# A change to a kernel

A Trainium2 kernel in raw Bass. Each change is traced through the code before it is run; then its result is given, and at the end why.

## The inputs

The reference program's inputs, by name, type and shape:

~~~text
L0_attn_x: float32 [4, 1024, 256]
L0_attn_conv_w: float32 [256, 1, 4]
L0_attn_conv_b: float32 [256]
L0_attn_Win: float32 [256, 80]
L0_attn_b_in: float32 [80]
L0_attn_Wout: float32 [16, 256]
L0_attn_b_out: float32 [256]
L0_attn_A_log: float32 [16]
L0_ffn_gate_w: float32 [8, 256]
L0_ffn_gate_b: float32 [8]
L0_ffn_w1: float32 [8, 256, 1024]
L0_ffn_b1: float32 [8, 1024]
L0_ffn_w2: float32 [8, 1024, 256]
L0_ffn_b2: float32 [8, 256]
L1_attn_a: float32 [64, 64]
L1_attn_b: float32 [64, 64]
L1_attn_c: float32 [64, 64]
L1_ffn_w_gate: float32 [704, 256]
L1_ffn_w_up: float32 [704, 256]
L1_ffn_w_down: float32 [256, 704]
~~~

## The kernel

This version passes the check below. Parts that the changes do not touch are left out, as marked.

~~~python
from contextlib import ExitStack
import concourse.bass as bass
from concourse import mybir
F32 = mybir.dt.float32
I32 = mybir.dt.int32
U32 = mybir.dt.uint32
ALU = mybir.AluOpType
ACT = mybir.ActivationFunctionType
AX_X = mybir.AxisListType.X
P = 128
B, L, D = 4, 1024, 256
TB = L // P
NT = B * TB
KT = D // P
LN_EPS = 1e-5
# ... lines 16 to 21 stand in the diff
SLOT_TILES = 2 * NT + E - 1
TAB = SLOT_TILES + 2
# ... lines 24 to 26 left out
NK, KD = 64, 64
CH = D // NK
UNITS = 2 * NT
# ... lines 30 to 36 stand in the diff
SHIFTS = 3
CARRY = TB - 1
# ... lines 39 to 46 left out
A_EPS = 1e-4
def build(nc, x, conv_w, conv_b, Win, b_in, Wout, b_out, A_log, gate_w, gate_b, w1, b1, w2, b2,
          ka, kb, kc, w_gate, w_up, w_down, out):
    ctx = ExitStack()
    with ctx:
# ... lines 52 to 57 left out
        k_rows = nc.dram_tensor("k_rows", [NK, 2 * P], F32, kind="Internal").ap()
        o_rows = nc.dram_tensor("o_rows", [NK, KD + P], F32, kind="Internal").ap()
        t_rows = nc.dram_tensor("t_rows", [P, NK, P], F32, kind="Internal").ap()
        w_rows = nc.dram_tensor("w_rows", [NK, P, KD], F32, kind="Internal").ap()
        v_rows = nc.dram_tensor("v_rows", [SHIFTS, NK, KD, KD], F32, kind="Internal").ap()
        x_tiles = x.rearrange("b (j p) d -> p (b j) d", p=P)
# ... lines 64 to 72 left out
        W2 = sb("W2", [P, E * HT * D])
        R = sb("R", [P, R_SIZE])
        X = sb("X", [P, NT, D])
        ident = sb("ident", [P, P])
# ... lines 77 to 79 left out
        rstd = sb("rstd", [P, NT])
        minus = sb("minus", [P, NT])
        stats = sb("stats", [P, 4, 6])
        neghalf = sb("neghalf", [P, 4])
        kac = sb("kac", [P, 2, KD])
# ... lines 85 to 91 left out
        def carve(region, at, *shape):
            n = 1
            for s in shape:
                n *= s
            v = region[:, at[0]:at[0] + n]
            at[0] += n
            if len(shape) > 1:
                names = "abcdef"[:len(shape)]
                v = v.rearrange("p (" + " ".join(names) + ") -> p " + " ".join(names),
                                **dict(zip(names, shape)))
            return v
        at = [0]
        Xf = X[:, :, :].rearrange("p i d -> p (i d)")
# ... lines 105 to 109 left out
        wq_w, wq_m = carve(Xf, at, FI), carve(Xf, at, FI)
        kprod = carve(Xf, [at[0] - 2 * FI], 8, KD)
        wq_max = carve(Xf, at, FI // FB)
# ... lines 113 to 120 stand in the diff
        s_na, s_e, s_l, s_dA, s_Ab, s_Q, s_t1, s_t2 = [carve(W2, at, NT, NS) for _ in range(8)]
        at = [0]
        scanA = carve(R, at, L)
        scanC = carve(R, at, L)
        winr = carve(R, at, KT, 5 * NS)
        w48b = carve(R, at, KT, PROJ)
        cw = carve(R, at, KT, TAPS)
        cb = carve(R, at, KT)
        binr = carve(R, at, 5 * NS)
        bin48 = carve(R, at, PROJ)
        alog = carve(R, at, NS)
        a_exp = carve(R, at, NS)
        a_neg = carve(R, at, NS)
        a_small = carve(R, at, NS)
        a_safe = carve(R, at, NS)
        a_inv = carve(R, at, NS)
        a_mask = carve(R, at, NS).bitcast(I32)
        woR = carve(R, at, D)
        gwr = carve(R, at, D)
        gwT = carve(R, at, KT, E)
# ... lines 141 to 147 stand in the diff
        kanorm = carve(R, at, KD)
        kmask = carve(R, at, 1)
        zero_rows = carve(R, at, D)
        before = carve(R, at, P)
# ... lines 152 to 154 left out
        at = [shared]
        r_p, r_t, r_oh1, r_oh2, r_p2, r_M, r_exc, r_slot = [carve(R, at, NT * E) for _ in range(8)]
# ... lines 157 to 176 left out
        T0 = R[:, 0:NK * P].rearrange("p (h n) -> p h n", h=NK)
        at = [0]
        G = carve(W1, at, NK, KD)
        assert at[0] <= W1_CUR
        at = [W1_CUR]
        vw = carve(W1, at, VROWS, KD + 1)
        at = [W1_CUR]
        wgu = [carve(W1, at, FT, D) for _ in range(2)]
        wdn = carve(W1, at, KT, FI)
        Vm = [V_first] + [carve(W1, at, PAIRS, KD) for _ in range(SHIFTS - 1)]
        O = carve(W1, at, PAIRS, P)
        at = [W1_CUR]
# ... lines 189 to 201 left out
        nb3, nb4 = [[carve(W1, at, 1) for _ in range(2)] for _ in range(2)]
        st3, st4 = carve(W1, at, 6), carve(W1, at, 6)
        assert at[0] <= O_AT
# ... lines 205 to 211 stand in the diff
        def bank(k):
            return psum[k // 2][:, k % 2, :]
        S = {}
        def s(name):
            if name not in S:
                S[name] = sem(name)
            return S[name]
        block = ctx.enter_context(nc.Block())
        ACT_CREDITS = ("hT_ready", "hT_ready")
        PE_CREDITS = ("y_done", "y_done", "down_done")
# ... lines 222 to 234 stand in the diff
                sp.dma_start(X[:, 4 * g:4 * g + 4, :], x_tiles[:, 4 * g:4 * g + 4, :]).then_inc(s(f"x_in{g}"), 16)
            sp.dma_start(vw[NK:P, 0, 1:], kb).then_inc(s("late_in"), 16)
# ... lines 237 to 243 stand in the diff
                sp.dma_start(woR[32 * b:32 * b + NS, :], Wout).then_inc(s("wo_in"), 16)
                sp.dma_start(woR[32 * b + NS:32 * b + NS + 1, :],
                             b_out.rearrange("(a n) -> a n", a=1)).then_inc(s("wo_in"), 16)
            sp.wait_ge(s("rows_zero"), 1)
            sp.dma_start(x1_rows[DUMMY:DUMMY + P, 0:D], zero_rows).then_inc(s("x1_stored"), 16)
# ... lines 249 to 257 stand in the diff
            for g in range(NT // 4):
                sp.wait_ge(s("x1_ready"), g + 1)
# ... lines 260 to 266 stand in the diff
            def expert_up(t, k, first=False):
                e = sp.value_load(tile_expert[0:1, bass.ds(t, 1)], min_val=0, max_val=E - 1)
                rows = w1[bass.ds(e, 1)].rearrange("a (k p) n -> p (a k) n", p=P)
# ... lines 270 to 272 left out
            sp.wait_ge(s("experts_ready"), 1)
# ... lines 274 to 286 stand in the diff
                             bass.AP(tensor=o_rows.tensor, offset=(2 * lo + par) * (KD + P) + 1,
                                     ap=[[1, KD], [2 * (KD + P), n], [1, P]])).then_inc(s("operators_in"), 16)
            def load_carry(m, par, lo):
                n = PAIRS // 2
                sp.dma_start(Vm[m][par * KD:(par + 1) * KD, lo:lo + n, :],
# ... lines 292 to 299 stand in the diff
            for t in range(2, SLOT_TILES):
# ... lines 301 to 304 left out
                if t == 20:
                    sp.wait_ge(s("v_step"), 2 * half)
                    store_w(half).then_inc(s("w_stored1"), 16)
                    sp.dma_start(v_rows[0], vw[0:NK, half:P, 1:]).then_inc(s("v_stored0"), 16)
                    sp.wait_ge(s("kk_done"), P // 8)
                    sp.dma_start(k_rows[:, P:2 * P], kk[NK:P, :]).then_inc(s("k_stored"), 16)
                    sp.dma_start(o_rows[:, KD:KD + P], kk[0:NK, :]).then_inc(s("k_stored"), 16)
                if t == 24:
# ... lines 313 to 322 stand in the diff
                    load_out(1, (t - 33) * 4)
                if t == 31:
                    sp.wait_ge(s("v_step"), 4 * half)
                    sp.dma_start(v_rows[1], vw[0:NK, half:P, 1:]).then_inc(s("v_stored1"), 16)
                if 41 <= t < 45:
                    load_carry(0, (t - 41) // 2, (t - 41) % 2 * (PAIRS // 2))
                if t == 50:
                    sp.wait_ge(s("v_step"), 8 * half)
                    sp.dma_start(v_rows[2], vw[0:NK, half:P, 1:]).then_inc(s("v_stored2"), 16)
# ... lines 332 to 342 left out
                    sp.dma_start(wdn, w_down.rearrange("(r p) n -> p r n", p=P)).then_inc(s("wq_in"), 16)
# ... lines 344 to 357 stand in the diff
                sp.dma_start(out_tiles[:, bass.ds(i, 1), :], X[:, bass.ds(i, 1), :]).then_inc(s("stored"), 16)
            sp.wait_ge(s("stored"), 16 * NT)
        @block.gpsimd
# ... lines 361 to 373 stand in the diff
                           allow_small_or_imprecise_dtypes=True).then_inc(s("pool_consts"), 1)
            nc.gpsimd.memset(neghalf[:, :], -0.5).then_inc(s("pool_consts"), 1)
            nc.gpsimd.memset(kones, 1.0).then_inc(s("pool_consts"), 1)
            nc.gpsimd.memset(vw[:, :, 0:1], 0.0).then_inc(s("pool_consts"), 1)
            nc.gpsimd.memset(woR, 0.0).then_inc(s("wo_zero"), 1)
            nc.gpsimd.memset(ABC.rearrange("p a b c d -> p (a b c d)"), 0.0).then_inc(s("pool_step"), 1)
            pool.wait_ge(s("pool_step"), 3)
            nc.gpsimd.memset(ABC[:, 1, :, :, NS:NS + 1], 1.0).then_inc(s("abc_ones"), 1)
            nc.gpsimd.memset(ABC[:, 2, :, :, NS:NS + 1], 1.0).then_inc(s("abc_ones"), 1)
# ... lines 383 to 454 left out
            def link(ins):
                steps["n"] += 1
                ins.then_inc(s("pool_link"), 1)
                pool.wait_ge(s("pool_link"), steps["base"] + steps["n"])
# ... lines 459 to 507 left out
        @block.scalar
# ... lines 509 to 531 stand in the diff
            nc.scalar.activation(s_l, s_e, ACT.Ln, bias=1.0).then_inc(s("soft_log"), 1)
            act.wait_ge(s("dA_ready"), 1)
            nc.scalar.activation(s_Ab, s_dA, ACT.Exp).then_inc(s("Abar_ready"), 1)
# ... lines 535 to 564 stand in the diff
            acts = [u for u in range(UNITS) if LO_OF[u % 8] == "act"]
            for n, u in enumerate(acts):
                if u >= LO_BUFS:
                    act.wait_ge(s("hot_used"), u - LO_BUFS + 1)
                nc.scalar.activation(hot_lo[u % LO_BUFS], iota[:, :], ACT.Square,
                                     bias=r_nlo[:, u % 2, u // 2:u // 2 + 1]).then_inc(s("act_square"), 1)
# ... lines 571 to 618 left out
            for k in range(KT):
# ... lines 620 to 622 left out
                nc.scalar.copy(wdnT[:, 0:FT - 1, k * P:(k + 1) * P], src[:, 0:FT - 1, :])
                nc.scalar.copy(wdnT[0:FLAST, FT - 1, k * P:(k + 1) * P], src[0:FLAST, FT - 1, :]).then_inc(s("wqT_ready"), 1)
            for g in range(NT // 4):
# ... lines 626 to 634 stand in the diff
            def gate_silu(i):
# ... lines 636 to 681 left out
        @block.tensor
# ... lines 683 to 691 stand in the diff
                        pe.wait_ge(s(f"x_in{(b * TB + 2 * jj) // 4}"), 16)
                    n = b * (TB // 2) + jj
                    if n >= 2:
                        pe.wait_ge(s("xT_ready"), n - 1)
                    for k in range(KT):
                        for j in range(2):
                            last = nc.tensor.transpose(bank(jj % 2)[:, 256 * k + P * j:256 * k + P * j + P],
                                                       X[:, b * TB + 2 * jj + j, k * P:(k + 1) * P], ident[:, :])
                    last.then_inc(s("x_transposed"), 1)
            def project(b):
                pe.wait_ge(s("convolved"), b + 1)
                if b == 0:
                    pe.wait_ge(s("w48_ready"), 1)
                if b >= 2:
                    pe.wait_ge(s("proj_read"), b - 1)
# ... lines 707 to 725 stand in the diff
            for kind in range(3):
                for j in range(TB):
                    last = nc.tensor.transpose(bank(2 * kind + j // 4)[:, P * (j % 4):P * (j % 4) + P],
                                               ABC[:, kind, j, :, :].rearrange("p b n -> p (b n)"), ident[:, :])
# ... lines 730 to 736 stand in the diff
                for i in range(4 * g, 4 * g + 4):
                    b, j = i // TB, i % TB
                    last = nc.tensor.matmul(psum[g % 2][:, (i % 4) // 2, 256 * (i % 2):256 * (i % 2) + 256],
# ... lines 740 to 778 stand in the diff
            count = {"pool": 0, "act": 0, "dve": 0}
            for u in range(UNITS):
                lo = LO_OF[u % 8]
                count[lo] += 1
                if lo == "pool":
                    pe.wait_ge(s("pool_lo"), count[lo])
                elif lo == "act":
                    pe.wait_ge(s("act_lo"), count[lo])
# ... lines 787 to 862 left out
            X4 = Xf.rearrange("p (b j d) -> p b j d", b=B, j=TB)
# ... lines 864 to 907 stand in the diff
            pe.wait_ge(s("wqT_ready"), n)
            pe.wait_ge(s("x2_ready"), NT // 4)
            pe.wait_ge(s("x2_ready_too"), NT // 4)
# ... lines 911 to 924 stand in the diff
                if not isinstance(i, int) or i:
# ... lines 926 to 988 left out
        def _(dve):
# ... lines 990 to 992 left out
            def link(ins):
                chain[0] += 1
                ins.then_inc(s(scope["sem"]), 1)
                dve.wait_ge(s(scope["sem"]), scope["base"] + chain[0])
# ... lines 997 to 999 left out
            V.tensor_copy(ksum[:, 3:4], ksum[:, 0:1]).then_inc(s("ksum_ready"), 1)
# ... lines 1001 to 1008 left out
            V.tensor_scalar(w48b[:, :, NS:], w48b[:, :, NS:], 0.5, None, ALU.mult).then_inc(s("w48_ready"), 1)
            link(V.reciprocal(ksum[:, 1:2], ksum[:, 0:1]))
# ... lines 1011 to 1033 stand in the diff
                            last.then_inc(s("tap_added"), 1)
                            if k == KT - 1:
                                dve.wait_ge(s("tap_added"), KT * ((TAPS - 2) * b + tap))
                last.then_inc(s("convolved"), 1)
            def proj_out(b):
                dve.wait_ge(s("proj_done"), b + 1)
# ... lines 1040 to 1049 stand in the diff
            bcA = lambda v: v.unsqueeze(1).broadcast_to([P, NT, NS])
# ... lines 1051 to 1053 left out
            V.tensor_copy(perm(2), tiles(proj[:, :, 2 * NS:])).then_inc(s("abc_ready"), 1)
            dve.wait_ge(s("soft_log"), 1)
            link(V.scalar_tensor_tensor(out=s_t1, in0=delta, scalar=0.0, in1=s_l, op0=ALU.max, op1=ALU.add))
            V.tensor_tensor(s_dA, s_t1, bcA(a_neg), ALU.mult).then_inc(s("dA_ready"), 1)
# ... lines 1058 to 1065 left out
            V.tensor_tensor(perm(1), tiles(s_Q), tiles(proj[:, :, NS:2 * NS]), ALU.mult).then_inc(s("abc_ready"), 1)
            dve.wait_ge(s("scanA_ready"), 2)
            dve.wait_ge(s("abc_transposed"), 4)
            link(V.tensor_tensor_scan(scanC, scanA, psum[1][:, :, :].rearrange("p a n -> p (a n)"), 0.0, ALU.mult, ALU.add))
            dve.wait_ge(s("abc_transposed"), 6)
# ... lines 1071 to 1079 stand in the diff
                link(last)
# ... lines 1081 to 1083 left out
                V.tensor_scalar(ve[:, 4 * g:4 * g + 4], mv[:, 4 * g:4 * g + 4, 1], LN_EPS, None, ALU.add).then_inc(s(done), 1)
            def ln1_in(g):
                dve.wait_ge(s("y1_done"), g + 1)
                xs = X[:, 4 * g:4 * g + 4, :].rearrange("p i d -> p (i d)")
# ... lines 1088 to 1092 left out
                ln1_in(g)
# ... lines 1094 to 1102 stand in the diff
            link(V.tensor_reduce(r_red[:, 1, :], te(r_t), AX_X, ALU.add))
            link(V.reciprocal(r_red[:, 1, :], r_red[:, 1, :]))
            V.tensor_tensor(te(r_p), te(r_t), bt(r_red[:, 1, :]), ALU.mult).then_inc(s("probs_ready"), 1)
# ... lines 1106 to 1188 left out
            def quantize(dst, src, n, w):
# ... lines 1190 to 1201 left out
                link(V.tensor_tensor(ww, ww, mm, ALU.add))
                link(V.tensor_tensor(ww, ww, mm, ALU.subtract))
# ... lines 1204 to 1210 stand in the diff
                    taps(t)
# ... lines 1212 to 1229 left out
            for g in range(NT // 4):
                ln2_in(g)
# ... lines 1232 to 1245 stand in the diff
                return Xf[:, bass.ds(i * D, D)] if not isinstance(i, int) else Xf[:, i * D:(i + 1) * D]
# ... lines 1247 to 1252 left out
            def after(n):
                dve.wait_ge(s(scope["sem"]), scope["base"] + n)
# ... lines 1255 to 1374 left out
~~~

## The check

Each version is built for the chip and then run in the instruction-level simulator with its race detector on. The run must end, and the outputs must be finite and agree with the reference within bounds. A version can fail by a data race, a semaphore race, a deadlock, NaN or inf, wrong values, a read of memory that it has not written, or a refusal by the build. The simulator fills memory that was never written with NaN and refuses most reads of bytes that still belong to an earlier tile. The race detector takes semaphore waits and drains, with what follows from them, as order. Queue order serves between TensorE's matmuls and transposes, except in the row-tile case below; on another engine it does not order a compute instruction's write after an earlier compute instruction's read, whatever the distance. It also counts as data races, when nothing orders them, two engines on one PSUM bank and 32-partition quadrant, reads included; two matmuls from different row tiles of one tiling mode into one bank and quadrant; and two Pool instructions in which different Q7 cores both read or both write the same 16 partitions, the cores being counted from each operand's start partition. A wait on an engine's compute instruction covers its earlier compute instructions. Most reads of SBUF or PSUM bytes last written under another tensor's name are refused, padding included.

## Change 1, to the kernel above

~~~diff
--- before.py
+++ after.py
@@ -16,6 +16,7 @@
 NS = 16
 TAPS = 4
 PROJ = 3 * NS
+XC = 3
 E = 8
 H = 1024
 HT = H // P
@@ -30,7 +31,7 @@
 LO_BUFS = 32
 LO_OF = ("pool", "act", "dve", "dve", "pool", "act", "dve", "dve")
 PAIRS = NK // 2
-QUAD = 4
+QUAD = 8
 BATCHES = PAIRS // QUAD
 VROWS = P
 VLAST = 511
@@ -113,8 +114,8 @@
         wq_scale, wq_inv = [kk[:, k * (FI // FB):(k + 1) * (FI // FB)] for k in range(2)]
         assert at[0] <= NT * D
         at = [0]
-        xT = carve(W2, at, 2, KT, L + 4)
-        xc = carve(W2, at, 2, KT, L)
+        xT = carve(W2, at, B, KT, L + 4)
+        xc = carve(W2, at, XC, KT, L)
         proj = carve(W2, at, NT, PROJ)
         assert at[0] <= E * HT * D
         at = [0]
@@ -141,7 +142,8 @@
         gbr = carve(R, at, E)
         b1r = carve(R, at, P)
         x1T = carve(R, at, 4, KT, P)
-        lgT = [scanA[:, 0:4 * P], scanA[:, 4 * P:]]
+        woT = scanA[:, 0:KT * P].rearrange("p (k n) -> p k n", k=KT)
+        woG, gsum = winr[:, 0, 0:E], winr[:, 1, 0:E]
         kar = carve(R, at, KD)
         ksum = carve(R, at, 8)
         kones = carve(R, at, P)
@@ -205,7 +207,7 @@
         at = [0]
         wguT = [carve(W2, at, KT, FI) for _ in range(2)]
         wdnT = carve(W2, at, FT, D)
-        carried = [[carve(W2, at, QUAD, B, CARRY, CH) for _ in range(2)] for _ in range(SHIFTS + 1)]
+        carried = [[carve(W2, at, 2, QUAD // 2, B, CARRY, CH) for _ in range(2)] for _ in range(SHIFTS + 1)]
         assert at[0] <= E * HT * D
         psum = [ctx.enter_context(nc.psum_tensor(f"bank{k}", [P, 2, 512], F32)) for k in range(4)]
         w1_cur = [W1[:, k * KT * H:(k + 1) * KT * H].rearrange("p (k n) -> p k n", k=KT) for k in range(2)]
@@ -222,13 +224,14 @@
         DVE_CREDITS = ("y_biased", "v_step")
         @block.sync
         def _(sp):
+            sp.dma_start(X[:, 0:4, :], x_tiles[:, 0:4, :]).then_inc(s("x_in0"), 16)
             sp.dma_start(cw, conv_w.rearrange("(k p) o t -> p k (o t)", p=P)).then_inc(s("consts_in"), 16)
             sp.dma_start(cb, conv_b.rearrange("(k p) -> p k", p=P), allow_slow_non_contiguous=True).then_inc(s("consts_in"), 16)
-            sp.dma_start(X[:, 0:4, :], x_tiles[:, 0:4, :]).then_inc(s("x_in0"), 16)
             for k in range(KT):
                 sp.dma_start(winr[:, k, :], Win[k * P:(k + 1) * P, :]).then_inc(s("consts_in"), 16)
             sp.dma_start(binr, b_in.rearrange("(a n) -> a n", a=1).broadcast_to([P, 5 * NS])).then_inc(s("consts_in"), 16)
             sp.dma_start(alog, A_log.rearrange("(a n) -> a n", a=1).broadcast_to([P, NS])).then_inc(s("consts_in"), 16)
+            sp.dma_start(gwr[0:E, :], gate_w).then_inc(s("gw_in"), 16)
             for k in range(2):
                 sp.dma_start(kar[k * NK:(k + 1) * NK, :], ka).then_inc(s("consts_in"), 16)
             for g in range(1, NT // 4):
@@ -237,7 +240,6 @@
             for k in range(2):
                 sp.dma_start(kac[k * NK:(k + 1) * NK, 1, :], kc).then_inc(s("late_in"), 16)
             sp.dma_start(gbr, gate_b.rearrange("(a n) -> a n", a=1).broadcast_to([P, E])).then_inc(s("late_in"), 16)
-            sp.dma_start(gwr[0:E, :], gate_w).then_inc(s("late_in"), 16)
             sp.dma_start(b1r[0:E * HT, :], b1.rearrange("e (q p) -> (e q) p", p=P)).then_inc(s("late_in"), 16)
             sp.wait_ge(s("wo_zero"), 1)
             for b in range(B):
@@ -249,9 +251,10 @@
             sp.dma_start(x1_rows[DUMMY:DUMMY + P, D:D + E], zero_rows[:, 0:E]).then_inc(s("x1_stored"), 16)
             sp.dma_start(x2_rows[DUMMY:DUMMY + P, :], zero_rows).then_inc(s("x1_stored"), 16)
             sp.dma_start(k_rows[:, 0:P], zero_rows[0:NK, 0:P]).then_inc(s("k_stored"), 16)
-            sp.wait_ge(s("late_in"), 16 * 6)
+            sp.wait_ge(s("late_in"), 16 * 5)
             sp.dma_start(o_rows[:, 0:KD], kac[0:NK, 1, :]).then_inc(s("k_stored"), 16)
             sp.wait_ge(s("abc_ready"), 3)
+            sp.wait_ge(s("logits_x"), B)
             for e in range(E):
                 sp.dma_start(W2[:, e * HT * D:(e + 1) * HT * D].rearrange("p (k n) -> p k n", k=HT),
                              w2[e].rearrange("(k p) n -> p k n", p=P)).then_inc(s("w2_in"), 16)
@@ -260,7 +263,6 @@
                 sp.dma_start(x1_tiles[:, 4 * g:4 * g + 4, :], X[:, 4 * g:4 * g + 4, :]).then_inc(s("x1_stored"), 16)
                 sp.dma_start(x2_tiles[:, 4 * g:4 * g + 4, :], X[:, 4 * g:4 * g + 4, :]).then_inc(s("x1_stored"), 16)
             sp.wait_ge(s("x1_stored"), 16 * (3 + 2 * (NT // 4)))
-            sp.wait_ge(s("x1_transposed"), NT // 4)
             sp.dma_start(B2, b2.rearrange("(a e) n -> a (e n)", a=1).broadcast_to([P, E * D])).then_inc(s("b2_in"), 16)
             sp.wait_ge(s("probs_ready"), 1)
             sp.dma_start(p1_tiles, r_p.rearrange("p (t e) -> p t e", e=E), allow_slow_non_contiguous=True).then_inc(s("p1_stored"), 16)
@@ -274,13 +276,13 @@
             for t in range(2):
                 expert_up(t, t, first=True)
             def turn_direct(n):
-                sp.dma_start(t_rows[:, 8 * n:8 * n + 8, :].rearrange("p h n -> h p n"),
-                             bass.AP(tensor=k_rows.tensor, offset=8 * n * 2 * P + P, ap=[[2 * P, 8], [-1, P], [1, P]])
+                sp.dma_start(t_rows[:, 2 * QUAD * n:2 * QUAD * (n + 1), :].rearrange("p h n -> h p n"),
+                             bass.AP(tensor=k_rows.tensor, offset=2 * QUAD * n * 2 * P + P, ap=[[2 * P, 2 * QUAD], [-1, P], [1, P]])
                              ).then_inc(s(f"t_stored{n}"), 16)
             half = VROWS // 2
             def load_direct(n):
                 sp.wait_ge(s(f"t_stored{n}"), 16)
-                sp.dma_start(T0[:, 8 * n:8 * n + 8, :], t_rows[:, 8 * n:8 * n + 8, :]).then_inc(s("operators_in"), 16)
+                sp.dma_start(T0[:, 2 * QUAD * n:2 * QUAD * (n + 1), :], t_rows[:, 2 * QUAD * n:2 * QUAD * (n + 1), :]).then_inc(s("operators_in"), 16)
             def load_out(par, lo):
                 n = PAIRS // 2
                 sp.dma_start(O[par * KD:(par + 1) * KD, lo:lo + n, :],
@@ -292,8 +294,8 @@
                              bass.AP(tensor=v_rows.tensor, offset=(m * NK + 2 * lo + par) * KD * KD,
                                      ap=[[KD, KD], [2 * KD * KD, n], [1, KD]])).then_inc(s("operators_in"), 16)
             def load_in(n):
-                sp.dma_start(G[:, 8 * n:8 * n + 8, :],
-                             w_rows[8 * n:8 * n + 8, :, :].rearrange("h t p -> t h p")).then_inc(s(f"g_in{n}"), 16)
+                sp.dma_start(G[:, 2 * QUAD * n:2 * QUAD * (n + 1), :],
+                             w_rows[2 * QUAD * n:2 * QUAD * (n + 1), :, :].rearrange("h t p -> t h p")).then_inc(s(f"g_in{n}"), 16)
             def store_w(lo):
                 return sp.dma_start(bass.AP(tensor=w_rows.tensor, offset=(P - 1 - lo) * KD,
                                             ap=[[P * KD, NK], [-KD, half], [1, KD]]), vw[NK:P, lo:lo + half, 1:])
@@ -313,10 +315,10 @@
                     sp.wait_ge(s("p1_stored"), 16)
                     sp.wait_ge(s("k_stored"), 16 * 4)
                     sp.wait_ge(s("v_stored0"), 16)
-                if 24 <= t < 40 and t % 2 == 0:
-                    turn_direct((t - 24) // 2)
-                if 26 <= t < 42 and t % 2 == 0:
-                    load_direct((t - 26) // 2)
+                if 24 <= t < 40 and t % 4 == 0:
+                    turn_direct((t - 24) // 4)
+                if 26 <= t < 42 and t % 4 == 2:
+                    load_direct((t - 26) // 4)
                 if t in (25, 29):
                     load_out(0, (t - 25) * 4)
                 if t in (33, 37):
@@ -344,14 +346,13 @@
                 if 56 <= t < 64:
                     load_carry(1 + (t - 56) // 4, (t - 56) // 2 % 2, (t - 56) % 2 * (PAIRS // 2))
             sp.wait_ge(s("h_done"), 2 * SLOT_TILES)
-            for n in range(2):
-                load_in(n)
+            load_in(0)
             sp.wait_ge(s("wq_ready"), 2 * FT + 2 * KT)
             sp.wait_ge(s("scattered0"), 16 * (SLOT_TILES // 2 + 1))
             sp.wait_ge(s("scattered1"), 16 * (SLOT_TILES // 2))
             for g in range(NT // 4):
                 sp.dma_start(X[:, 4 * g:4 * g + 4, :], x2_tiles[:, 4 * g:4 * g + 4, :]).then_inc(s(f"x_in{g}"), 16)
-            for n in range(2, BATCHES):
+            for n in range(1, BATCHES):
                 load_in(n)
             with sp.Fori(0, NT) as i:
                 sp.wait_ge(s("rows_done"), i + 1)
@@ -361,13 +362,14 @@
         def _(pool):
             pool.sem_inc(s("y_free"), 2)
             nc.gpsimd.memset(ident[:, :], 0.0).then_inc(s("pool_step"), 1)
+            pool.wait_ge(s("pool_step"), 1)
+            nc.gpsimd.affine_select(out=ident[:, :], in_=ident[:, :], compare_op=ALU.not_equal, fill=1.0, base=0,
+                                    pattern=[[-1, P]], channel_multiplier=1).then_inc(s("ident_ready"), 1)
             nc.gpsimd.memset(before, 1.0).then_inc(s("pool_step"), 1)
             nc.gpsimd.memset(xT[:, :, :, 0:1], 0.0).then_inc(s("padded"), 1)
             nc.gpsimd.memset(xT[:, :, :, L + 1:L + 4], 0.0).then_inc(s("padded"), 1)
             nc.gpsimd.memset(xc[:, :, :, L - 1:L], 0.0).then_inc(s("padded"), 1)
             pool.wait_ge(s("pool_step"), 2)
-            nc.gpsimd.affine_select(out=ident[:, :], in_=ident[:, :], compare_op=ALU.not_equal, fill=1.0, base=0,
-                                    pattern=[[-1, P]], channel_multiplier=1).then_inc(s("pool_consts"), 1)
             nc.gpsimd.affine_select(out=before, in_=before, compare_op=ALU.is_gt, fill=0.0, base=0,
                                     pattern=[[1, P]], channel_multiplier=-1).then_inc(s("pool_consts"), 1)
             nc.gpsimd.iota(iota[:, :], pattern=[[1, P]], base=0, channel_multiplier=0,
@@ -509,23 +511,24 @@
         def _(act):
             for name in ACT_CREDITS:
                 act.sem_inc(s(name), 1)
-            act.wait_ge(s("consts_in"), 16 * 8)
-            nc.scalar.activation(a_exp, alog, ACT.Exp).then_inc(s("a_exp"), 1)
-            act.wait_ge(s("padded"), 3)
             for b in range(B):
-                m = b % 2
-                if b >= 2:
-                    act.wait_ge(s("convolved"), b - 1)
                 for jj in range(TB // 2):
                     act.wait_ge(s("x_transposed"), b * (TB // 2) + jj + 1)
-                    nc.scalar.copy(xT[:, m, :, 1 + 256 * jj:257 + 256 * jj],
+                    nc.scalar.copy(xT[:, b, :, 1 + 256 * jj:257 + 256 * jj],
                                    bank(jj % 2).rearrange("p (k n) -> p k n", k=KT)).then_inc(s("xT_ready"), 1)
+                if b == 0:
+                    act.wait_ge(s("consts_in"), 16 * 8)
+                    act.wait_ge(s("padded"), 3)
                 act.wait_ge(s("xT_ready"), (b + 1) * (TB // 2))
-                if b >= 2:
-                    act.wait_ge(s("proj_done"), b - 1)
+                if b >= XC:
+                    act.wait_ge(s("proj_done"), b - XC + 1)
                 for k in range(KT):
-                    nc.scalar.activation(xc[:, m, k, 0:L - 1], xT[:, m, k, 0:L - 1], ACT.Identity, bias=cb[:, k:k + 1],
+                    nc.scalar.activation(xc[:, b % XC, k, 0:L - 1], xT[:, b, k, 0:L - 1], ACT.Identity, bias=cb[:, k:k + 1],
                                          scale=cw[:, k, 0:1]).then_inc(s("first_tap"), 1)
+                if b == 0:
+                    nc.scalar.activation(a_exp, alog, ACT.Exp).then_inc(s("a_exp"), 1)
+            act.wait_ge(s("wo_turned"), 1)
+            nc.scalar.copy(woT.rearrange("p k n -> p (k n)"), bank(3)[:, 0:KT * P]).then_inc(s("woT_ready"), 1)
             act.wait_ge(s("soft_arg"), 1)
             nc.scalar.activation(s_e, s_na, ACT.Exp).then_inc(s("act_step"), 1)
             act.wait_ge(s("act_step"), 1)
@@ -535,30 +538,14 @@
             for k in range(2):
                 act.wait_ge(s("abc_transposed"), k + 1)
                 nc.scalar.copy(scanA[:, 512 * k:512 * k + 512], bank(k)).then_inc(s("scanA_ready"), 1)
-            def logits_out(g):
-                act.wait_ge(s("logits_turned"), g + 1)
-                if g >= 2:
-                    act.wait_ge(s("logits_done"), g - 1)
-                nc.scalar.copy(lgT[g % 2][0:E, :], bank(7)[0:E, :]).then_inc(s("lgT_ready"), 1)
             def ln_apply(g, root, done, n=4):
                 act.wait_ge(s(root), g + 1)
                 for j in range(4 * g, 4 * g + n):
                     last = nc.scalar.activation(X[:, j, :], X[:, j, :], ACT.Identity, bias=minus[:, j:j + 1],
                                                 scale=rstd[:, j:j + 1])
                 last.then_inc(s(done), 1)
-            def x1_out(g):
-                act.wait_ge(s("x1_transposed"), g + 1)
-                if g:
-                    act.wait_ge(s("logits_turned"), g)
-                nc.scalar.copy(x1T.rearrange("p i k n -> p (i k n)"),
-                               psum[2][:, :, :].rearrange("p a n -> p (a n)")).then_inc(s("x1T_ready"), 1)
-            for g in range(NT // 4 + 2):
-                if g < NT // 4:
-                    ln_apply(g, "ln1_root", "x1_ready")
-                if g >= 1 and g < NT // 4 + 1:
-                    x1_out(g - 1)
-                if g >= 2:
-                    logits_out(g - 2)
+            for g in range(NT // 4):
+                ln_apply(g, "ln1_root", "x1_ready")
             act.wait_ge(s("centered"), 1)
             nc.scalar.activation(r_t, r_p, ACT.Exp).then_inc(s("route_exp"), 1)
             act.wait_ge(s("places_ready"), 1)
@@ -626,9 +613,12 @@
                 ln_apply(g, "ln2_root", "x2_ready", 3)
             for n in range(BATCHES):
                 for m in range(SHIFTS + 1):
-                    act.wait_ge(s("state_done"), (SHIFTS + 1) * n + m + 1)
-                    nc.scalar.copy(carried[m][n % 2].rearrange("p q b j c -> p (q b j c)"),
-                                   bank(n % 2)[:, 0:QUAD * B * CARRY * CH]).then_inc(s("state_read"), 1)
+                    if m == 0:
+                        act.wait_ge(s("state_entered"), n + 1)
+                    else:
+                        act.wait_ge(s("state_done"), SHIFTS * n + m)
+                    nc.scalar.copy(carried[m][n % 2].rearrange("p a q b j c -> p a (q b j c)"),
+                                   psum[n % 2][:, :, 0:QUAD // 2 * B * CARRY * CH]).then_inc(s("state_read"), 1)
             def x_evac(i, k):
                 act.wait_ge(s("qx_transposed"), i + 1)
                 nc.scalar.copy(qxT[k].rearrange("p k n -> p (k n)"), bank(7)[:, D:2 * D]).then_inc(s("qxT_ready"), 1)
@@ -683,9 +673,7 @@
         def _(pe):
             for name in PE_CREDITS:
                 pe.sem_inc(s(name), 1)
-            pe.wait_ge(s("pool_consts"), 6)
-            pe.wait_ge(s("ksum_ready"), 1)
-            nc.tensor.matmul(bank(6)[:, 0:1], kones[0:NK, :], ksum[0:NK, 3:4], start=True, stop=True).then_inc(s("kmean_done"), 1)
+            pe.wait_ge(s("ident_ready"), 1)
             def x_turned(b):
                 for jj in range(TB // 2):
                     if jj % 2 == 0:
@@ -707,19 +695,53 @@
                 for j in range(TB):
                     for k in range(KT):
                         last = nc.tensor.matmul(bank(4 + b % 2)[:, PROJ * j:PROJ * (j + 1)],
-                                                xc[:, b % 2, k, P * j:P * (j + 1)], w48b[:, k, :],
+                                                xc[:, b % XC, k, P * j:P * (j + 1)], w48b[:, k, :],
                                                 start=(k == 0), stop=(k == KT - 1))
                 last.then_inc(s("proj_done"), 1)
             x_turned(0)
-            for b in range(1, B):
-                x_turned(b)
-                project(b - 1)
-            project(B - 1)
-            pe.wait_ge(s("late_in"), 16 * 6)
-            for k in range(KT):
-                last = nc.tensor.transpose(bank(6)[:, k * E:(k + 1) * E], gwr[0:E, k * P:(k + 1) * P], ident[0:E, 0:E])
-            last = nc.tensor.transpose(bank(7)[:, 0:E * HT], b1r[0:E * HT, :], ident[0:E * HT, 0:E * HT])
-            last.then_inc(s("gwT_done"), 1)
+            pe.wait_ge(s("pool_consts"), 5)
+            pe.wait_ge(s("ksum_ready"), 1)
+            nc.tensor.matmul(bank(2)[:, 0:1], kones[0:NK, :], ksum[0:NK, 3:4], start=True, stop=True).then_inc(s("kmean_done"), 1)
+            def gate_turned():
+                pe.wait_ge(s("gw_in"), 16)
+                for k in range(KT):
+                    last = nc.tensor.transpose(bank(7)[:, P + k * E:P + (k + 1) * E], gwr[0:E, k * P:(k + 1) * P], ident[0:E, 0:E])
+                last.then_inc(s("gwT_done"), 1)
+            def logits_in(b):
+                pe.wait_ge(s("xT_ready"), (b + 1) * (TB // 2))
+                pe.wait_ge(s("gwT_ready"), 1)
+                for j in range(TB):
+                    i = b * TB + j
+                    for k in range(KT):
+                        last = nc.tensor.matmul(bank(6)[:, E * i:E * (i + 1)], xT[:, b, k, 1 + P * j:1 + P * (j + 1)],
+                                                gwT[:, k, :], start=(i == 0 and k == 0), stop=False, skip_group_check=True)
+                last.then_inc(s("logits_x"), 1)
+            def out_turned():
+                pe.wait_ge(s("wo_in"), 16 * 2 * B)
+                for k in range(KT):
+                    last = nc.tensor.transpose(bank(3)[:, k * P:(k + 1) * P], woR[:, k * P:(k + 1) * P], ident[:, :])
+                last.then_inc(s("wo_turned"), 1)
+            gate_turned()
+            x_turned(1)
+            x_turned(2)
+            logits_in(0)
+            project(0)
+            x_turned(3)
+            logits_in(1)
+            project(1)
+            out_turned()
+            project(2)
+            logits_in(2)
+            project(3)
+            logits_in(3)
+            pe.wait_ge(s("late_in"), 16 * 5)
+            nc.tensor.transpose(bank(7)[:, 0:E * HT], b1r[0:E * HT, :], ident[0:E * HT, 0:E * HT])
+            pe.wait_ge(s("woT_ready"), 1)
+            for at_, left in ((E * HT, woT), (E * HT + E, None)):
+                for k in range(KT):
+                    last = nc.tensor.matmul(bank(7)[:, at_:at_ + E], kones if left is None else left[:, k, :], gwT[:, k, :],
+                                            start=(k == 0), stop=(k == KT - 1), skip_group_check=True)
+            last.then_inc(s("woG_done"), 1)
             pe.wait_ge(s("abc_ones"), 2)
             pe.wait_ge(s("abc_ready"), 3)
             pe.wait_ge(s("proj_read"), B)
@@ -730,7 +752,6 @@
                     if j % 4 == 3:
                         last.then_inc(s("abc_transposed"), 1)
             pe.wait_ge(s("scanC_ready"), 2)
-            pe.wait_ge(s("wo_in"), 16 * 2 * B)
             def out_rows(g):
                 if g >= 2:
                     pe.wait_ge(s("y1_read"), g - 1)
@@ -740,39 +761,18 @@
                                             scanC[32 * b:32 * b + NS + 1, P * j:P * (j + 1)],
                                             woR[32 * b:32 * b + NS + 1, :], start=True, stop=True)
                 last.then_inc(s("y1_done"), 1)
-            def gate_rows(g):
-                pe.wait_ge(s("x1_ready"), g + 1)
-                if g:
-                    pe.wait_ge(s("x1T_ready"), g)
-                for i in range(4):
-                    for k in range(KT):
-                        last = nc.tensor.transpose(psum[2][:, i // 2, 256 * (i % 2) + P * k:256 * (i % 2) + P * k + P],
-                                                   X[:, 4 * g + i, P * k:P * (k + 1)], ident[:, :])
-                last.then_inc(s("x1_transposed"), 1)
             def logits(g):
-                pe.wait_ge(s("x1T_ready"), g + 1)
-                if g:
-                    pe.wait_ge(s("lgT_ready"), g)
-                for k in range(KT):
-                    last = nc.tensor.matmul(bank(7)[0:E, :].rearrange("p (i n) -> p i n", i=4), gwT[:, k, :],
-                                            x1T[:, :, k, :], start=(k == 0), stop=(k == KT - 1))
-                last.then_inc(s("logits_turned"), 1)
-            def logits_back(g):
-                pe.wait_ge(s("lgT_ready"), g + 1)
-                for i in range(4):
-                    last = nc.tensor.transpose(bank(6)[:, E * (4 * g + i):E * (4 * g + i + 1)],
-                                               lgT[g % 2][0:E, P * i:P * (i + 1)], ident[0:E, 0:E])
+                for i in range(4 * g, 4 * g + 4):
+                    b, j = i // TB, i % TB
+                    last = nc.tensor.matmul(bank(6)[:, E * i:E * (i + 1)], scanC[32 * b:32 * b + NS + 1, P * j:P * (j + 1)],
+                                            woG[32 * b:32 * b + NS + 1, :], start=False, stop=True, skip_group_check=True)
                 last.then_inc(s("logits_done"), 1)
-            pe.wait_ge(s("gwT_ready"), 1)
-            for g in range(NT // 4 + 4):
-                if g < NT // 4:
-                    out_rows(g)
-                if 2 <= g < NT // 4 + 2:
-                    gate_rows(g - 2)
-                if 3 <= g < NT // 4 + 3:
-                    logits(g - 3)
-                if g >= 4:
-                    logits_back(g - 4)
+            out_rows(0)
+            pe.wait_ge(s("woG_ready"), 1)
+            for g in range(NT // 4):
+                if g + 1 < NT // 4:
+                    out_rows(g + 1)
+                logits(g)
             pe.wait_ge(s("picked"), 1)
             nc.tensor.matmul(bank(0)[:, 0:NT * E], before, r_M, start=True, stop=True).then_inc(s("ranks_done"), 1)
             nc.tensor.matmul(bank(1)[:, 0:NT * E], r_ones, r_M, start=True, stop=True).then_inc(s("ranks_done"), 1)
@@ -864,44 +864,48 @@
             def channels(n, q, par):
                 h = (n * QUAD + q) * 2 + par
                 return h, X4[:, :, :, h * CH:(h + 1) * CH]
-            def state(n):
-                return bank(n % 2)[:, 0:QUAD * B * CARRY * CH].rearrange("p (q b j c) -> p q b j c", q=QUAD, b=B, j=CARRY)
-            def rows_out(n, par):
-                return bank(2 + 2 * (n % 2) + par).rearrange("p (b j q c) -> p b j q c", b=B, j=TB, q=QUAD)
+            def state(n, q):
+                a, r = q // (QUAD // 2), q % (QUAD // 2)
+                return psum[n % 2][:, a, r * B * CARRY * CH:(r + 1) * B * CARRY * CH].rearrange(
+                    "p (b j c) -> p b j c", b=B, j=CARRY)
+            def held(m, n, q):
+                return carried[m][n % 2][:, q // (QUAD // 2), q % (QUAD // 2), :, :, :]
+            def rows_out(par, q):
+                return psum[2 + par][:, q // (QUAD // 2), :].rearrange(
+                    "p (b j q c) -> p b j q c", b=B, j=TB, q=QUAD // 2)[:, :, :, q % (QUAD // 2), :]
             def enter(n):
                 pe.wait_ge(s(f"g_in{n}"), 16)
                 for q in range(QUAD):
                     for par in range(2):
                         h, xs = channels(n, q, par)
-                        last = nc.tensor.matmul(state(n)[par * KD:(par + 1) * KD, q, :, :, :], G[:, h, :],
-                                                xs[:, :, 0:CARRY, :], start=(q == 0), stop=False, skip_group_check=True)
-                last.then_inc(s("state_done"), 1)
+                        last = nc.tensor.matmul(state(n, q)[par * KD:(par + 1) * KD], G[:, h, :], xs[:, :, 0:CARRY, :],
+                                                start=(q % (QUAD // 2) == 0), stop=False, skip_group_check=True)
+                last.then_inc(s("state_entered"), 1)
             def carry(n, m):
                 d = 1 << m
                 pe.wait_ge(s("state_read"), (SHIFTS + 1) * n + m + 1)
                 for q in range(QUAD):
                     for par in range(2):
                         ps = slice(par * KD, (par + 1) * KD)
-                        last = nc.tensor.matmul(state(n)[ps, q, :, d:CARRY, :], Vm[m][ps, n * QUAD + q, :],
-                                                carried[m][n % 2][ps, q, :, 0:CARRY - d, :],
+                        last = nc.tensor.matmul(state(n, q)[ps, :, d:CARRY, :], Vm[m][ps, n * QUAD + q, :],
+                                                held(m, n, q)[ps, :, 0:CARRY - d, :],
                                                 start=False, stop=(m == SHIFTS - 1), skip_group_check=True)
                 last.then_inc(s("state_done"), 1)
-            def direct(n, lo):
-                if lo == 0 and n >= 2:
-                    pe.wait_ge(s("conv_read"), 2 * (n - 1))
-                for q in range(lo, lo + QUAD // 2):
+            def direct(n):
+                if n:
+                    pe.wait_ge(s("conv_read"), 4 * n)
+                for q in range(QUAD):
                     for par in range(2):
                         h, xs = channels(n, q, par)
-                        nc.tensor.matmul(rows_out(n, par)[:, :, :, q, :], T0[:, h, :], xs,
-                                         start=(q == 0), stop=False, skip_group_check=True)
+                        nc.tensor.matmul(rows_out(par, q), T0[:, h, :], xs,
+                                         start=(q % (QUAD // 2) == 0), stop=False, skip_group_check=True)
             def leave(n):
                 pe.wait_ge(s("state_read"), (SHIFTS + 1) * (n + 1))
                 for q in range(QUAD):
                     for par in range(2):
                         ps = slice(par * KD, (par + 1) * KD)
-                        last = nc.tensor.matmul(rows_out(n, par)[:, :, 1:TB, q, :], O[ps, n * QUAD + q, :],
-                                                carried[SHIFTS][n % 2][ps, q, :, :, :],
-                                                start=False, stop=True, skip_group_check=True)
+                        last = nc.tensor.matmul(rows_out(par, q)[:, :, 1:TB, :], O[ps, n * QUAD + q, :],
+                                                held(SHIFTS, n, q)[ps], start=False, stop=True, skip_group_check=True)
                 last.then_inc(s("conv_done"), 1)
             pe.wait_ge(s("operators_in"), 16 * (BATCHES + 4 + 4 * SHIFTS))
             pe.wait_ge(s("xgT_ready"), SLOT_TILES + 1)
@@ -911,14 +915,13 @@
             enter(0)
             for b in range(BATCHES):
                 carry(b, 0)
-                direct(b, 0)
-                carry(b, 1)
                 if b:
                     leave(b - 1)
-                carry(b, 2)
+                carry(b, 1)
                 if b + 1 < BATCHES:
                     enter(b + 1)
-                direct(b, QUAD // 2)
+                carry(b, 2)
+                direct(b)
             leave(BATCHES - 1)
             def qx_cols(i, k):
                 pe.wait_ge(s("qx_ready"), i + 1)
@@ -1011,23 +1014,12 @@
             V.tensor_scalar(kanorm, kar, ksum[:, 1:2], None, ALU.mult)
             a_1, c_1 = kac[:, 0, :], kac[:, 1, :]
             link(V.tensor_copy(a_1, kar))
-            dve.wait_ge(s("kmean_done"), 1)
-            link(V.tensor_scalar(kmask.bitcast(I32), bank(6)[:, 0:1], 1.0 / NK, 1e-4, ALU.mult, ALU.is_gt))
-            link(V.copy_predicated(a_1, kmask.bitcast(I32).broadcast_to([P, KD]), kanorm))
-            link(V.tensor_copy(vw[0:NK, 0, 1:], kac[0:NK, 0, :]))
-            dve.wait_ge(s("pool_consts"), 6)
-            dve.wait_ge(s("a_exp"), 1)
-            V.tensor_scalar(a_neg, a_exp, -1.0, None, ALU.mult)
-            V.tensor_scalar(a_small, a_exp, A_EPS, None, ALU.is_lt)
-            link(V.tensor_scalar(a_mask, a_exp, A_EPS, None, ALU.is_lt))
-            link(V.tensor_tensor(a_safe, a_neg, a_small, ALU.subtract))
-            link(V.reciprocal(a_inv, a_safe))
             def convolve(b):
-                m = b % 2
+                m = b % XC
                 dve.wait_ge(s("first_tap"), KT * (b + 1))
                 for tap in range(1, TAPS):
                     for k in range(KT):
-                        last = V.scalar_tensor_tensor(out=xc[:, m, k, 0:L - 1], in0=xT[:, m, k, tap:tap + L - 1],
+                        last = V.scalar_tensor_tensor(out=xc[:, m, k, 0:L - 1], in0=xT[:, b, k, tap:tap + L - 1],
                                                       scalar=cw[:, k, tap:tap + 1], in1=xc[:, m, k, 0:L - 1],
                                                       op0=ALU.mult, op1=ALU.add)
                         if tap < TAPS - 1:
@@ -1040,10 +1032,26 @@
                 V.tensor_tensor(proj[:, b * TB:(b + 1) * TB, :], bank(4 + b % 2)[:, 0:TB * PROJ].rearrange("p (j n) -> p j n", n=PROJ),
                                 bin48.unsqueeze(1).broadcast_to([P, TB, PROJ]), ALU.add).then_inc(s("proj_read"), 1)
             convolve(0)
-            for b in range(1, B):
+            dve.wait_ge(s("gwT_done"), 1)
+            V.tensor_copy(gwT.rearrange("p k n -> p (k n)"), bank(7)[:, P:P + KT * E]).then_inc(s("gwT_ready"), 1)
+            for b in range(1, XC):
                 convolve(b)
-                proj_out(b - 1)
-            proj_out(B - 1)
+            proj_out(0)
+            convolve(3)
+            proj_out(1)
+            dve.wait_ge(s("kmean_done"), 1)
+            link(V.tensor_scalar(kmask.bitcast(I32), bank(2)[:, 0:1], 1.0 / NK, 1e-4, ALU.mult, ALU.is_gt))
+            link(V.copy_predicated(a_1, kmask.bitcast(I32).broadcast_to([P, KD]), kanorm))
+            link(V.tensor_copy(vw[0:NK, 0, 1:], kac[0:NK, 0, :]))
+            dve.wait_ge(s("pool_consts"), 5)
+            dve.wait_ge(s("a_exp"), 1)
+            V.tensor_scalar(a_neg, a_exp, -1.0, None, ALU.mult)
+            V.tensor_scalar(a_small, a_exp, A_EPS, None, ALU.is_lt)
+            link(V.tensor_scalar(a_mask, a_exp, A_EPS, None, ALU.is_lt))
+            link(V.tensor_tensor(a_safe, a_neg, a_small, ALU.subtract))
+            link(V.reciprocal(a_inv, a_safe))
+            proj_out(2)
+            proj_out(3)
             dve.wait_ge(s("proj_read"), B)
             delta = proj[:, :, 0:NS]
             dve.wait_ge(s("abc_ones"), 2)
@@ -1071,9 +1079,10 @@
             for k in range(2):
                 V.tensor_tensor(scanC[:, 512 * k:512 * k + 512], scanC[:, 512 * k:512 * k + 512], bank(4 + k),
                                 ALU.mult).then_inc(s("scanC_ready"), 1)
-            dve.wait_ge(s("gwT_done"), 1)
+            dve.wait_ge(s("woG_done"), 1)
             V.tensor_copy(b1T[:, :], bank(7)[:, 0:E * HT])
-            V.tensor_copy(gwT.rearrange("p k n -> p (k n)"), bank(6)[:, 0:KT * E]).then_inc(s("gwT_ready"), 1)
+            V.tensor_copy(woG, bank(7)[:, E * HT:E * HT + E])
+            V.tensor_copy(gsum, bank(7)[:, E * HT + E:E * HT + 2 * E]).then_inc(s("woG_ready"), 1)
             def ln_var(g, done):
                 for j in range(4):
                     last = V.bn_stats(stats[:, j, :], X[:, 4 * g + j, :])
@@ -1094,9 +1103,14 @@
             te = lambda v: v.rearrange("p (t e) -> p t e", e=E)
             bt = lambda v: v.unsqueeze(2).broadcast_to([P, NT, E])
             be = lambda v: v.unsqueeze(1).broadcast_to([P, NT, E])
+            dve.wait_ge(s("ln1_root"), NT // 4)
+            dve.wait_ge(s("late_in"), 16 * 5)
+            dve.wait_ge(s("route_consts"), 5)
+            link(V.tensor_tensor(te(r_t), be(gsum), bt(minus[:, :]), ALU.mult))
+            V.tensor_tensor(te(r_t), te(r_t), be(gbr), ALU.add)
             dve.wait_ge(s("logits_done"), NT // 4)
-            dve.wait_ge(s("route_consts"), 5)
-            link(V.tensor_tensor(te(r_p), te(bank(6)[:, 0:NT * E]), be(gbr), ALU.add))
+            link(V.tensor_tensor(te(r_p), te(bank(6)[:, 0:NT * E]), bt(rstd[:, :]), ALU.mult))
+            link(V.tensor_tensor(r_p, r_p, r_t, ALU.add))
             link(V.tensor_reduce(r_red[:, 0, :], te(r_p), AX_X, ALU.max))
             V.tensor_tensor(te(r_p), te(r_p), bt(r_red[:, 0, :]), ALU.subtract).then_inc(s("centered"), 1)
             dve.wait_ge(s("route_exp"), 1)
@@ -1204,7 +1218,7 @@
                 return V.tensor_tensor(blocks(dst), blocks(ww), each(q_scale), ALU.mult)
             prep = [(wgu[m][0:(P if r < FT - 1 else FLAST), r, :], P if r < FT - 1 else FLAST, D)
                     for m in range(2) for r in range(FT)] + [(wdn[:, k, FHALF * a:FHALF * (a + 1)], P, FHALF) for k in range(KT) for a in range(2)]
-            dve.wait_ge(s("late_in"), 16 * 6)
+            dve.wait_ge(s("late_in"), 16 * 5)
             for t in range(SLOT_TILES):
                 if t < 16:
                     v_steps(8 * t, 8 * t + 8)
@@ -1232,14 +1246,15 @@
                 if g:
                     ln2_apply(g - 1)
             ln2_apply(NT // 4 - 1)
-            xs = Xf.rearrange("p (i n q r c) -> p n r i q c", i=NT, n=BATCHES, q=QUAD, r=2)
+            xs = Xf.rearrange("p (i n a q r c) -> p n r a i q c", i=NT, n=BATCHES, a=2, r=2, c=CH)
             for n in range(BATCHES):
                 dve.wait_ge(s("conv_done"), n + 1)
-                for par in range(2):
-                    V.tensor_tensor(xs[:, n, par], xs[:, n, par],
-                                    bank(2 + 2 * (n % 2) + par).rearrange("p (i q c) -> p i q c", i=NT, q=QUAD), ALU.add
-                                    ).then_inc(s("conv_read"), 1)
-            dve.wait_ge(s("conv_read"), 2 * BATCHES)
+                for a in range(2):
+                    for par in range(2):
+                        V.tensor_tensor(xs[:, n, par, a], xs[:, n, par, a],
+                                        psum[2 + par][:, a, :].rearrange("p (i q c) -> p i q c", i=NT, c=CH), ALU.add
+                                        ).then_inc(s("conv_read"), 1)
+            dve.wait_ge(s("conv_read"), 4 * BATCHES)
             scope["sem"], chain[0] = "tile_step", 0
             STEPS_Q = 16
             def rows(i):
~~~

### Trace

**1. Hunks in order.**
- Constants: `XC = 3`, `QUAD = 8`, so `BATCHES` = 32/8 = 4.
- W2: `xT` gets B buffers and `xc` gets 3.
- R: `lgT` goes; `woT` lies over scanA, and `woG`/`gsum` over winr.
- `carried` is reshaped into two halves.
- SP: `gw_in` is split from `late_in` (6 to 5), W2 loads wait `logits_x`, the `x1_transposed` wait goes, and turn/load batches double.
- Pool: ident is signalled by `ident_ready`, and `pool_consts` falls to 5.
- ACT: conv buffers change, the woT copy is new, x1_out/logits_out go, and state evacuation covers two banks.
- PE: logits become x-part plus y-part in bank 6; gate, woT and woG use banks 7 and 3; kmean moves to bank 2; the tail is rebatched.
- DVE: reordered prologue, woG/gsum copies, routing from raw logits, conv reads 4 per batch.

**2. Space in W2.** xT is 4·2·1028 = 8224, xc is 3·2·1024 = 6144 and proj is 32·48 = 1536. The sum is 15904 elements against E·HT·D = 16384. This is 1920 bytes under, so it fits.

**3. Counts.** `late_in` loses only gwr, and all printed waits say 5. `consts_in` is cw, cb, two winr, binr, alog and two kar, which is 8. `pool_consts` is before, iota, neghalf, kones and vw, which is 5. Counts agree.

**4. Can the prologue hang?** PE order is x_turned(0), kmean, gate_turned, x_turned(1), x_turned(2), logits_in(0), project(0), x_turned(3). logits_in(0) needs `gwT_ready`, which DVE raises after convolve(0); that needs ACT's first taps of b=0. ACT at b=3 waits `proj_done` >= 1, from project(0), and project(0) needs only convolved 1. DVE convolve(3) follows proj_out(0). project(2) waits `proj_read` >= 1 and project(3) waits 2; DVE supplies both after convolve(3) at the latest. No cycle.

**5. Buffers xc and xT.** xc for b=3 reuses slot 0. ACT's wait on `proj_done` >= 1 covers project(0)'s reads and, through `convolved`, DVE's. xT is no longer reused until the W2 loads, which wait `abc_ready` 3 and `logits_x` 4. ACT's first copies precede the `padded` wait but write columns 1..1024, while Pool writes 0 and 1025..1027. Disjoint.

**6. Banks 7, 3 and 2.** gate_turned fills bank 7 columns 128..143, and DVE reads them before `gwT_ready`, on which logits_in(0) waits before the b1r transpose. out_turned fills bank 3, ACT copies it, and PE waits `woT_ready` before the matmuls that read woT and the abc transposes. kmean in bank 2 is read by DVE ahead of its `abc_ready` signals. woT in scanA is read by PE before the abc transposes on which ACT waits before rewriting scanA. Each reuse has a wait.

**7. Accumulation flags in bank 6.** `start=(i == 0 and k == 0)` clears the whole bank once. Each later column group finds clear bits at k=0 and overwrites, then adds at k=1. The y part uses `start=False` and adds. The arithmetic is rstd·(x+y)·g + minus·gsum + b, with gsum from kones times gwT. The numbers are sound.

**8. Is the y part ordered in bank 6?** It reads `scanC[32 * b:32 * b + NS + 1, ...]` and `woG[32 * b:32 * b + NS + 1, :]`: 17 rows starting at partition 0, 32, 64 or 96 as b = i // 8. The Trainium skill's TensorE page takes the row tile from the operands' start partition, so each b is a different 32-row tile. All write `bank(6)[:, E * i:E * (i + 1)]`, one bank and all four quadrants. The removed logits matmuls all read operands from partition 0, so never came from different row tiles.

Hand run:
- g=0: out_rows(1), logits(0) (i 0..3, b=0).
- g=1: out_rows(2), logits(1) (i 4..7, b=0).
- g=2: out_rows(3), logits(2) (i 8..11, b=1).

So i=7 comes from row tile 0 and i=8 from row tile 32, in the same mode, bank and quadrants. Disjoint columns do not help: the PSUM page says different row tiles may not access one bank at the same time and leaves synchronization to software.

**9. Does any wait stand between them?** `logits(g)` contains none. Between them only `out_rows(3)` waits, for `y1_read` >= 2. That is DVE's read of group 1, released by `y1_done` 2 from out_rows(1). out_rows(1) was issued before logits(0), so its completion says nothing of logits(1). The first wait that covers logits(1) would be on `y1_done` 4 (out_rows(3) comes after it), which returns as `y1_read` 4 in out_rows(5), at g=4, after logits(2). `woG_ready` was consumed once, before the loop. The same gap returns at logits(3)/logits(4), b=1 to 2, and logits(5)/logits(6), b=2 to 3.

By contrast out_rows(2), b=1, rewrites psum[0] after out_rows(0), b=0, but waits `y1_read` >= 1, which orders it. Queue order is expressly not enough across row tiles. The four out_rows(3) matmuls in between give distance but no semaphore.

**10. The tail, briefly.** state uses 4·4·7·4 = 448 columns per bank, and rows_out 4·8·4·4 = 512. carry has row tile par writing partitions of par, so quadrants differ; leave has each par in its own `psum[2 + par]`. direct(n) waits `conv_read` 4n, raised after leave(n-1), which is issued earlier: no hang. enter(b+1) reuses psum[(b+1)%2] after leave(b-1) waited `state_read` 4b. ACT's rewriting of carried for batch b+1 waits `state_entered` b+2, issued after leave(b-1)'s reads. In DVE the split 4·2·4·2·4 = 256 matches h = (8n+q)·2+par.

**11. B2 load without `x1_transposed`.** The removed wait protected PE's transposes of X, which are gone. B2's placement is in lines left out, so nothing is claimed about it.

**12. Weighing.** Deadlock, space and arithmetic show no fault. The unordered bank 6 writes from different row tiles in step 9 exist on every schedule, since no semaphore path connects logits(1) to logits(2). The forecast is a data race report on PSUM bank 6. The remaining doubt is whether the detector lets the intervening matmuls count as separation.

Verdict before the run: it fails with a data race (chance of passing: 17 in 100).

### Result

The version failed with a data race.

~~~text
PsumBankConflict: PSUM bank conflict (core 0): PE WRITE(bank3) and the earlier PE WRITE(bank3) both use PSUM bank 6, partitions 0-31, and nothing orders them: the earlier instruction is PE instruction #246 and engine PE is only synchronized with PE instructions through #234. PSUM collision: two Tensor Engine matmuls from different row tiles (stationary operands at SBUF partitions 0 and 32, tiling mode 32x128) write the same PSUM bank quadrant (partitions 0-127 and 0-127) without ordering. The PE array runs different row tiles of one tiling mode concurrently; on trn2 this is NRT error 1004 (PSUM_COLLISION) at 4 or more fp32 columns per matmul and silently wrong sums at 1-2 columns.
Prior Instruction I-3762 :  PE Matmult out=[dt.float32@bank3_set+56:[[1024, 128], [1, 8]]] in=[dt.float32@R_set+2048:[[8320, 17], [1, 8]], dt.float32@R_set+1920:[[8320, 17], [1, 128]]] start_tensor_calc=False stop_tensor_calc=True tile_size=(32, 128) tile_position=(0, 0)  update:S[logits_done]++1
Current Instruction I-3768 :  PE Matmult out=[dt.float32@bank3_set+64:[[1024, 128], [1, 8]]] in=[dt.float32@R_set+268288:[[8320, 17], [1, 8]], dt.float32@R_set+267264:[[8320, 17], [1, 128]]] start_tensor_calc=False stop_tensor_calc=True tile_size=(32, 128) tile_position=(32, 0) 
~~~

## Trying a fix

Step 9 found it: no wait parts `logits(1)` from `logits(2)`. I-3762 is i = 7, column 56, row tile 0, raising `logits_done`; I-3768 is i = 8, column 64, row tile 32. Both write bank 6. The repair needs a completion wait at each change of b.

~~~diff
--- before.py
+++ after.py
@@ -763,4 +763,6 @@
                 last.then_inc(s("y1_done"), 1)
             def logits(g):
+                if g and 4 * g % TB == 0:
+                    pe.wait_ge(s("logits_done"), g)
                 for i in range(4 * g, 4 * g + 4):
                     b, j = i // TB, i % TB
~~~

At g = 2, 4 and 6 the tensor queue waits for all earlier y-part groups, so matmuls with operands at partitions 0, 32, 64 and 96 no longer meet unordered in bank 6. The g increments precede the wait and the next follows it, so it adds neither a hang nor a semaphore race. The final count stays 8. `out_rows` alternates banks and already waits on `y1_read`. The remaining doubt is a fault hidden later, in the tail or in left-out lines. Chance of passing: 84 in 100.

The patched version passed the check.

The run confirms that the wait at g = 2, 4 and 6 closes the race and that no later fault fails the check; the patched version was not run on a chip. The patch cures the fault and orders only the three changes of b. It rules out any overlap of y-part matmuls from neighbouring row tiles there, and keeps the rest of the change. The printed code shows no other place to mend.

## Why change 1 failed

The deciding rule, from the Trainium skill's PSUM page and the message, is that different row tiles of one tiling mode need synchronization within one bank and quadrant; disjoint columns and queue order do not provide it. Before the change, the logits products and the transposes back all took their operands from partition 0, so queue order was enough for them.

For overlapping matmuls of 8 columns the message and the PSUM page give error 1004, so the hazard is real on trn2. The simulator run does not tell whether these two would overlap on a chip, with four `out_rows(3)` matmuls between them.

The trace in hindsight. The forecast was right. Steps 8 and 9 decided it, and they hold.

Step 4, "project(0) needs only convolved 1", is false: it also waits `w48_ready` >= 1, which DVE raises before `convolve(0)`, so no cycle follows.

Step 5, "xT is no longer reused until the W2 loads", is false: `s_na` to `s_t2` are carved from W2 at 0, 8·32·16 = 4096 elements, over xT batches 0 and 1 (4112). They are protected: `proj_read` 4 follows project(3), issued after `logits_in(0)` and `logits_in(1)`.

Step 11 left B2's placement open because its lines are left out. The result settles step 12's doubt: matmuls in between do not count as order.

To carry over. When matmuls of one tiling mode whose operands start in different row tiles write one PSUM bank and quadrant, find the semaphore wait or explicit drain at each change of row tile and check which instruction it actually covers; disjoint columns and TensorE queue order do not serve.
